# A change to a kernel

A Trainium2 kernel in raw Bass. Each change is traced through the code before it is run; then its result is given, and at the end why.

## The inputs

From the reference program:

~~~python
kernel_name = 'mk_recurrent_d2_jaxref_r8_8e54d6'
~~~

The reference program's inputs, by name, type and shape:

~~~text
L0_attn_x: float32 [4, 512, 128]
L0_attn_w_q: float32 [128, 128]
L0_attn_b_q: float32 [128]
L0_attn_w_k: float32 [128, 128]
L0_attn_b_k: float32 [128]
L0_attn_w_v: float32 [128, 32]
L0_attn_b_v: float32 [32]
L0_attn_rms_q_w: float32 [8]
L0_attn_rms_k_w: float32 [8]
L0_attn_w_o: float32 [128, 128]
L0_attn_b_o: float32 [128]
L0_ffn_gate_w: float32 [128, 8]
L0_ffn_gate_b: float32 [8]
L0_ffn_w1: float32 [8, 128, 512]
L0_ffn_b1: float32 [8, 512]
L0_ffn_w2: float32 [8, 512, 128]
L0_ffn_b2: float32 [8, 128]
L1_attn_ln1_g: float32 [128]
L1_attn_ln1_b: float32 [128]
L1_attn_wq: float32 [128, 128]
L1_attn_bq: float32 [128]
L1_attn_wk: float32 [128, 128]
L1_attn_bk: float32 [128]
L1_attn_wv: float32 [128, 128]
L1_attn_bv: float32 [128]
L1_attn_wproj: float32 [128, 128]
L1_attn_bproj: float32 [128]
L1_attn_ln2_g: float32 [128]
L1_attn_ln2_b: float32 [128]
L1_attn_w1: float32 [128, 512]
L1_attn_b1: float32 [512]
L1_attn_w2: float32 [512, 128]
L1_attn_b2: float32 [128]
L1_ffn_gate_w: float32 [8, 128]
L1_ffn_gate_b: float32 [8]
L1_ffn_expert_bias: float32 [8]
L1_ffn_w1: float32 [8, 128, 512]
L1_ffn_b1: float32 [8, 512]
L1_ffn_w2: float32 [8, 512, 128]
L1_ffn_b2: float32 [8, 128]
~~~

## The kernel

This version passes the check below. Parts that the changes do not touch are left out, as marked.

~~~python
from contextlib import ExitStack
import concourse.bass as bass
import numpy as np
from concourse import mybir
F32 = mybir.dt.float32
BF16 = mybir.dt.bfloat16
ALU = mybir.AluOpType
ACT = mybir.ActivationFunctionType
AX = mybir.AxisListType
P = 128
D = 128
B, T = 4, 512
NT = T // P
NTT = B * NT
H, HD = 16, 8
NU = T // 64
NE, DF = 8, 512
FC = DF // P
WB = 2 * DF + FC + D
NXT = NTT + NE
NG = NXT // 2
# ... lines 22 to 35 left out
    "edges": (("shl", 3 * P), ("edge", 1024)),
}
PERIODS = range(1, 11)
# ... lines 39 to 45 stand in the diff
JOIN_AT = [at(4, 2), at(4, 8), at(5, 4), at(6, 2)]
# ... lines 47 to 53 stand in the diff
    def __call__(self, ins):
        self.n += 1
        ins.then_inc(self.sem, 1)
        self.eng.wait_ge(self.sem, self.n)
    def beside(self, ins):
        self.n += 1
        ins.then_inc(self.sem, 1)
    def meet(self):
        self.eng.wait_ge(self.sem, self.n)
class Bank:
    def __init__(self):
        self.held = None
    def take(self, eng, freed_by, count):
        if self.held is not None:
            eng.wait_ge(*self.held)
        self.held = (freed_by, count)
def flat(t):
    return t[:, :, :].rearrange("p n e -> p (n e)")
def block_kernel(nc, a, out, dbg):
    with ExitStack() as ctx:
# ... lines 74 to 78 left out
        ps_turn = ctx.enter_context(nc.psum_tensor("ps_turn", [P, 2, 512], F32))
        ps_proj = ctx.enter_context(nc.psum_tensor("ps_proj", [P, 2, 512], F32))
        SLOT = [ps_score[:, n, :] for n in range(2)]
        EX, ED, CT, M = ps_turn[:, 0, :], ps_turn[:, 1, :], ps_proj[:, 0, :], ps_proj[:, 1, :]
        blob = {}
        W = {}
        for name, fields in BLOBS.items():
            dt = BF16 if name in ("masks", "edges") else F32
            blob[name] = sb(name, [P, sum(n for _, n in fields)], dt)
            lo = 0
# ... lines 89 to 98 left out
        earlier = W["cnst"][:, 0:P]
# ... lines 100 to 106 left out
        xrT = sb("xrT", [P, B * T])
        q2raw = sb("q2raw", [P, B * T])
        s_out = sb("s_out", [P, NTT * D])
        moe = sb("moe", [P, NTT * D])
        spread = sb("spread", [P, B * T])
        tj = xrT[:, 3 * T:4 * T]
# ... lines 113 to 127 left out
        mstats = sb("mstats", [P, NT, 6])
# ... lines 129 to 204 left out
        hidden = q2raw[:, :].rearrange("p (c n) -> p c n", c=FC)
        x3 = a["x"].rearrange("b (t p) d -> p (b t) d", p=P)
        out3 = out.rearrange("b (t p) d -> p (b t) d", p=P)
# ... lines 208 to 228 left out
        dve_chain = sem("dve_chain")
# ... lines 230 to 243 left out
        j_e = sem("j_tanh")
        j_x = sem("j_joined")
        stored = sem("stored")
# ... lines 247 to 263 left out
        class Experts:
            def __init__(self):
                self.loaded = [sem(f"x_in_ring{n}") for n in range(2)]
                self.turned, self.kept = sem("x_turned"), sem("x_turned_kept")
                self.up, self.biased, self.hidden = sem("x_up"), sem("x_biased"), sem("x_hidden")
                self.down, self.y, self.y_biased = sem("x_down"), sem("x_y"), sem("x_y_biased")
                self.stored = sem("x_stored")
# ... lines 271 to 278 left out
            def store(self, sp, g):
                i = g % NG
                sp.wait_ge(self.y_biased, g + 1)
                sp.dma_start(sorted_y[2 * i * P:2 * (i + 1) * P, :].rearrange("(n p) d -> p n d", p=P),
                             ys[:, 2 * (g % 2):2 * (g % 2) + 2, :]).then_inc(self.stored, 16)
# ... lines 284 to 297 left out
            def pe_down(self, te, g, up_bank):
                te.wait_ge(self.hidden, g + 1)
# ... lines 300 to 310 left out
            def act_hidden(self, ac, g):
                ac.wait_ge(self.biased, 2 * g + 2)
                h_ = hT[:, :, :].rearrange("p n k -> p (n k)")
                nc.scalar.activation(h_, h_, ACT.Gelu if g < NG else ACT.Relu).then_inc(self.hidden, 1)
            def act_out(self, ac, g):
                ac.wait_ge(self.down, g + 1)
                if g >= 2:
                    ac.wait_ge(self.stored, 16 * (g - 1))
                nc.scalar.activation(ys[:, 2 * (g % 2):2 * (g % 2) + 2, :].rearrange("p n k -> p (n k)"),
                                     EX[:, 0:2 * P], ACT.Copy).then_inc(self.y, 1)
            def vec_bias(self, dv, g):
                for n, bank in enumerate((EX, ED)):
                    dv.wait_ge(self.up, 2 * g + n + 1)
                    if n == 0 and g >= 1:
                        dv.wait_ge(self.down, g)
                    nc.vector.tensor_tensor(hT[:, n, :].rearrange("p (c k) -> p c k", c=FC), bank.rearrange("p (c k) -> p c k", c=FC),
                                            b1s[:, 2 * (g % 2) + n, :, None].broadcast_to([P, FC, P]), ALU.add).then_inc(self.biased, 1)
            def pool_bias(self, po, g):
                po.wait_ge(self.y, g + 1)
                po.wait_ge(self.loaded[g % 2], 48 * (g // 2 + 1))
                at_ = slice(2 * (g % 2), 2 * (g % 2) + 2)
                nc.gpsimd.tensor_tensor(ys[:, at_, :], ys[:, at_, :], b2r[:, at_, :], ALU.add).then_inc(self.y_biased, 1)
        ex = Experts()
# ... lines 334 to 366 left out
        class Mlp:
            var, rstd, h = sem("m_var"), sem("m_rstd"), sem("m_h")
            tr, hT, up, act = sem("m_turned"), sem("m_turned_kept"), sem("m_up"), sem("m_hidden")
            b2, dn, out = sem("m_out_bias"), sem("m_down"), sem("m_out")
        f, g1, m1 = First, Second, Mlp
# ... lines 372 to 375 left out
        TILES = (1, 2, 3, 0)
# ... lines 377 to 380 left out
        def halves(m, w):
            lo = 64 * m + 32 * w
            return ((0, lo, 64),) if lo + 64 <= T else ((0, lo, 32), (32, 0, 32))
        def tensor_program(te):
            misc, exb, edb = Bank(), Bank(), Bank()
# ... lines 386 to 419 left out
            def values0(b):
                misc.take(te, f.v, b + 1)
                te.matmul(M[0:64, 0:32], xnT[:, b * T + T - 64:b * T + T], W["L0_wv"], start=True, stop=True)
                te.matmul(M[64:128, 0:32], xnT[:, b * T:b * T + 64], W["L0_wv"], start=True, stop=True)
                for u in range(1, NU):
                    ins = te.matmul(M[:, 32 * u:32 * u + 32], xnT[:, b * T + 64 * u - 64:b * T + 64 * u + 64],
                                    W["L0_wv"], start=True, stop=True)
                ins.then_inc(f.vp, 1)
# ... lines 428 to 474 left out
            def inverse_sum(b):
                te.wait_ge(f.inv, b + 1)
                misc.take(te, f.sinv, b + 1)
                te.matmul(M[:, 0:NT * H], ones[:, :], inv[:, :, :].rearrange("p t h -> p (t h)"), start=True, stop=True).then_inc(f.tot, 1)
            def turn_fitness(b):
                te.wait_ge(f.fit, 2 * b + 2)
                misc.take(te, f.fTs, b + 1)
                te.transpose(M[:, 0:P], fitshift[:, :], ident).then_inc(f.fT, 1)
            def spread_fitness(b):
                te.wait_ge(f.fTs, b + 1)
                misc.take(te, f.q2, b + 1)
                for t in range(NT):
                    ins = te.matmul(M[:, t * P:(t + 1) * P], fsel[:, t, :], fitT[0:64, :], start=True, stop=True)
                ins.then_inc(f.spread, 1)
# ... lines 489 to 542 left out
            def project_out(s, L, b, n):
                te.wait_ge(s.hTs, NT * b + n + 1)
                te.matmul(M[:, P:2 * P], headT[:, :], W[f"L{L}_wo"], start=True, stop=True).then_inc(s.op, 1)
# ... lines 546 to 566 left out
            def values1(b, c):
                misc.take(te, g1.v, 4 * b + 2 * c + 2)
                for m in range(4):
                    lo = b * T + 64 * (4 * c + m)
# ... lines 571 to 603 left out
            def turn_max(b):
                te.wait_ge(g1.mx, NU * (b + 1))
                misc.take(te, g1.shf, b + 1)
                te.transpose(M[:, 0:P], gm[:, b % 2, :], ident).then_inc(g1.shT, 1)
# ... lines 608 to 645 left out
            def mlp_turn(c):
                te.wait_ge(m1.h, NT * (c + 1))
                misc.take(te, m1.hT, c + 1)
                for t in range(NT):
                    ins = te.transpose(M[:, t * P:(t + 1) * P], hx[:, t * D:(t + 1) * D], ident)
                ins.then_inc(m1.tr, 1)
            def mlp_up(c, half):
                place = PLACE["up", 1, c, half]
                te.wait_ge(m1.hT, c + 1)
                slots[place].take(te, m1.act, FC * c + 2 * half + 2)
                for n in range(2):
                    ch = 2 * half + n
                    te.matmul(SLOT[place][:, n * T:(n + 1) * T], W["L1_mw1"][:, ch * P:(ch + 1) * P], hxT[:, :],
                              start=True, stop=True).then_inc(m1.up, 1)
# ... lines 660 to 670 stand in the diff
            project0(0, 1)
            turn_norm(0, 1)
            square_sums(0)
# ... lines 674 to 684 left out
            for p in PERIODS:
                b0, b1, c = p - 1, p - 5, p - 7
                for k in range(STEPS):
# ... lines 688 to 693 stand in the diff
                            turn_back(f, b0 - 1, u // 2 - 1)
                    if 0 <= b1 - 1 < B and u >= 0:
# ... lines 696 to 701 stand in the diff
                        scores1(b1, k)
                    if k == 0:
                        if 0 <= b0 - 2 < B:
# ... lines 705 to 718 stand in the diff
                        if k == 2:
# ... lines 720 to 734 stand in the diff
                        if s == JOIN_AT[n] + 3:
                            gates(1, n)
                        if s - PROJECT_AT[n] in (0, 1):
# ... lines 738 to 748 stand in the diff
                        if k == 5:
                            mlp_turn(c)
                        if k in (6, 7):
# ... lines 752 to 773 left out
        def scalar_program(ac):
            def keep_turned(L, c):
                n = B * L + c
                ac.wait_ge(n_tr, n + 1)
                nc.scalar.activation((xnT, xrT)[L][:, c * T:(c + 1) * T], ED, ACT.Copy).then_inc(n_xT, 1)
# ... lines 779 to 792 left out
            def tanh(b, n):
# ... lines 794 to 797 left out
                nc.scalar.activation(th[:, n % 2, :], SLOT[PLACE["p1", 0, b, n]], ACT.Tanh, scale=0.5).then_inc(f.th, 1)
            def exp(s, L, b, u):
# ... lines 800 to 803 left out
                elif L == 1:
                    ac.wait_ge(f.pv, NU * B)
# ... lines 806 to 822 left out
            def keep_in1(b, z):
# ... lines 824 to 829 left out
                nc.scalar.activation((q32, k32)[z][:, :], M, ACT.Identity, bias=fold[:, z:z + 1],
                                     scale=(float(HD) ** -0.5, 1.0)[z]).then_inc((g1.qe, g1.ke)[z], 1)
            def keep_values1(b, c):
                ac.wait_ge(g1.vp, 2 * b + c + 1)
                if c == 0:
                    if b < 2:
                        ac.wait_ge(g1.clear, b + 1)
                    else:
                        ac.wait_ge(g1.pv, NU * (b - 1))
                for w in range(2):
                    r = slice(64 * w, 64 * w + 64)
                    nc.scalar.activation(v[r, b % 2, 4 * c:4 * c + 4, :].rearrange("p m (h e) -> p m h e", e=18)[:, :, :, 9 * w:9 * w + 8],
# ... lines 842 to 856 stand in the diff
                    nc.scalar.activation(hidden[:, ch, :], SLOT[PLACE["up", 1, c, half]][:, n * T:(n + 1) * T], ACT.Gelu,
                                         bias=fold[:, 4 + ch:5 + ch]).then_inc(m1.act, 1)
            keep_turned(0, 0)
# ... lines 860 to 863 left out
            keep_turned(0, 2)
            keep_turned(0, 3)
            for p in PERIODS:
# ... lines 867 to 872 stand in the diff
                        exp(f, 0, b0 - 1, u)
                    if 0 <= b1 - 1 < B and u >= 0:
                        exp(g1, 1, b1 - 1, u)
                    if 0 <= b0 < B and k < NU:
# ... lines 877 to 882 left out
                    for n in range(B):
                        if s == JOIN_AT[n]:
                            join_tanh(0, n)
                        if s == JOIN_AT[n] + 2:
                            keep_turned(1, n)
                        if s - PROJECT_AT[n] in (0, 1):
                            keep_in1(n, s - PROJECT_AT[n])
# ... lines 890 to 901 left out
                    if 0 <= b1 - 1 < B:
                        if u in (5, 7):
# ... lines 904 to 919 stand in the diff
                        if 0 <= b1 - 1 < B:
                            keep_context(g1, b1 - 1, NT - 1)
        def vector_program(dv):
            st = Steps(dv, dve_chain)
            def norm_stats(L, c):
                if L == 0:
                    dv.wait_ge(x_in[c], 16)
                for t in range(c * NT, (c + 1) * NT):
                    st.beside(nc.vector.bn_stats(stats[:, t, :], x[:, t * D:(t + 1) * D]))
                st.meet()
                for t in range(c * NT, (c + 1) * NT):
                    st.beside(nc.vector.bn_aggr(mv[:, t, :], stats[:, t, :]))
                st.meet()
                v_ = mv[:, c * NT:(c + 1) * NT, 1]
                if L == 0:
                    nc.vector.tensor_scalar(var[:, c, 0, :], v_, LN_EPS, None, ALU.add).then_inc(n_var, 1)
                else:
# ... lines 937 to 939 left out
                    nc.vector.tensor_scalar(var[:, c, 1, :], lnt[:, :], LN_EPS, None, ALU.add).then_inc(n_var, 1)
            def normalise_x(L, c):
                dv.wait_ge(n_rstd, B * L + c + 1)
                if L == 1:
# ... lines 944 to 948 left out
                    for t in range(NT):
                        i = c * NT + t
                        nc.vector.tensor_scalar(xraw[:, t * D:(t + 1) * D], x[:, i * D:(i + 1) * D], mv[:, i, 0:1],
                                                rboth[:, c, t:t + 1], ALU.subtract, ALU.mult).then_inc(n_xr, 1)
                for t in range(NT):
                    i = c * NT + t
                    nc.vector.tensor_scalar(xn[:, i * D:(i + 1) * D], x[:, i * D:(i + 1) * D], mv[:, i, 0:1],
                                            rstd[:, c, 0, t:t + 1], ALU.subtract, ALU.mult).then_inc(n_xn, 1)
# ... lines 957 to 966 left out
            def keep_gates(L):
                dv.wait_ge(n_gp, B * (L + 1))
                bank = (CT, EX)[L][:, 0:P].rearrange("p (t e) -> p t e", e=NE)
                if L == 0:
                    dv.wait_ge(in_["second"], 16)
                    nc.vector.tensor_tensor(gate[:, :, :], bank, W["L0_gb"][:, None, :].broadcast_to([P, NTT, NE]), ALU.add).then_inc(n_gate, 1)
                    dv.wait_ge(n_gate, 1)
                else:
                    nc.vector.tensor_tensor(gate[:, :, :], bank, unscale[:, :, None].broadcast_to([P, NTT, NE]), ALU.mult).then_inc(n_gate, 1)
# ... lines 976 to 993 left out
            def tile_experts(L):
# ... lines 995 to 1003 left out
                st.beside(nc.vector.memset(first8[:, 0:1], 0.0))
                st(nc.vector.tensor_copy(first8[:, 1:NE], tiles8[:, 0:NE - 1]))
                got = running(first8, last8, NE, lambda t_, lo, hi: t_[:, lo:hi])
                st(nc.vector.tensor_tensor(count8[:, :], got[:, :], tiles8[:, :], ALU.add))
                st(nc.vector.tensor_tensor(reached[:, :, :], tile_no[:, :, None].broadcast_to([P, NXT, NE]),
                                           count8[:, None, :].broadcast_to([P, NXT, NE]), ALU.is_ge))
                st(nc.vector.tensor_reduce(expertf[:, :], reached[:, :, :], AX.X, ALU.add))
                nc.vector.tensor_scalar(expert[:, :], expertf[:, :], float(NE - 1), None, ALU.min).then_inc(r_exp, 1)
                return got
            def positions(first):
                st(nc.vector.tensor_scalar(tiles8[:, :], first[:, :], float(P), None, ALU.mult))
                st(nc.vector.tensor_tensor(before_tile[:, :, :], before_tile[:, :, :], tiles8[:, None, :].broadcast_to([P, NTT, NE]), ALU.add))
                st(nc.vector.tensor_tensor(before_tile[:, :, :], before_tile[:, :, :],
                                           ED[:, 0:P].rearrange("p (t e) -> p t e", e=NE), ALU.add))
                st(nc.vector.tensor_tensor(before_tile[:, :, :], before_tile[:, :, :], pick8b[:, :, :], ALU.mult))
# ... lines 1019 to 1037 stand in the diff
                    dv.wait_ge(f.rk, b)
                nc.vector.tensor_scalar(mean, M[:, 0:P], 1.0 / HD, RMS_EPS, ALU.mult, ALU.add).then_inc(f.mean, 1)
            def rms_inverse(b):
                dv.wait_ge(f.root, b + 1)
                st(nc.vector.reciprocal(root, root))
                st(nc.vector.tensor_tensor(rtmp, root, root, ALU.mult))
                st(nc.vector.tensor_tensor(rtmp, rtmp, mean, ALU.mult))
                st(nc.vector.tensor_scalar(rtmp, rtmp, -0.5, 1.5, ALU.mult, ALU.add))
                nc.vector.tensor_tensor(root, root, rtmp, ALU.mult).then_inc(f.rr, 1)
            def normalise(b, z):
                dv.wait_ge((f.rq, f.rk)[z], b + 1)
                full = (qn[b % 2], k32[:, :])[z]
                nc.vector.scalar_tensor_tensor(out=full, in0=(q32, k32)[z][:, :], scalar=rms[:, z:z + 1], in1=M,
                                               op0=ALU.mult, op1=ALU.mult).then_inc((f.qn, f.kn)[z], 1)
                dv.wait_ge((f.qn, f.kn)[z], b + 1)
                if b >= 1:
                    dv.wait_ge(*(q_packed0, k_packed0)[z](b - 1))
                split(dv, st, (qh, kh)[z], full, (f.qpart, f.kpart)[z], 3 * b)
            def reduce0(b, n):
                t, hf = n // 2, n % 2
                dv.wait_ge(f.th, NU * b + n + 1)
                nc.vector.tensor_reduce(gmx[b % 2][:, t, :].rearrange("p (a r) -> p a r", a=2)[:, :, 4 * hf:4 * hf + 4],
                                        SLOT[PLACE["p1", 0, b, n]].rearrange("p (a j k) -> p a j k", a=2, k=P),
                                        AX.X, ALU.max).then_inc(f.mx, 1)
                nc.vector.tensor_reduce(tsum[:, t, :].rearrange("p (a r) -> p a r", a=2)[:, :, 4 * hf:4 * hf + 4],
                                        th[:, n % 2, :].rearrange("p (a j k) -> p a j k", a=2, k=P),
                                        AX.X, ALU.add).then_inc(f.sum, 1)
            def keep_values0(b):
                dv.wait_ge(f.vp, b + 1)
                if b == 0:
                    dv.wait_ge(v0_made, 4)
                if b >= 2:
                    dv.wait_ge(f.pv, NU * (b - 1))
                nc.vector.tensor_tensor(v0[b % 2].rearrange("p u (g e) -> p u g e", e=32)[:, :, :, 0:8],
                                        M[:, 0:256].rearrange("p (u g e) -> p u g e", g=4, e=8),
                                        W["L0_bv"].rearrange("p (g e) -> p g e", e=8)[:, None, :, :].broadcast_to([P, NU, 4, 8]),
                                        ALU.add).then_inc(f.v, 1)
            def inverse(b):
                dv.wait_ge(f.sum, NU * b + NU)
                st(nc.vector.tensor_tensor(inv[:, :, :], tsum[:, :, :], tab_nm[:, :, None].broadcast_to([P, NT, H]), ALU.add))
                st(nc.vector.tensor_scalar(inv[:, :, :], inv[:, :, :], 1.0 / (2 * T), 1.0, ALU.mult, ALU.add))
                nc.vector.reciprocal(inv[:, :, :], inv[:, :, :]).then_inc(f.inv, 1)
            def fitness(b):
                dv.wait_ge(f.tot, b + 1)
                nc.vector.tensor_reduce(sinv[:, :], M[:, 0:NT * H].rearrange("p (t h) -> p h t", h=H), AX.X, ALU.add).then_inc(f.sinv, 1)
                dv.wait_ge(f.sinv, b + 1)
                st(nc.vector.reciprocal(sinv[:, :], sinv[:, :]))
                f_ = fitshift[:, 0:64].rearrange("p (h t) -> p t h", t=NT)
                nc.vector.tensor_tensor(f_, inv[:, :, :], sinv[:, None, :].broadcast_to([P, NT, H]), ALU.mult).then_inc(f.fit, 1)
                dv.wait_ge(f.fit, 2 * b + 1)
                nc.vector.scalar_tensor_tensor(out=fitshift[:, 64:128].rearrange("p (h t) -> p t h", t=NT), in0=gmx[b % 2], scalar=-1.0,
                                               in1=f_, op0=ALU.mult, op1=ALU.mult).then_inc(f.fit, 1)
            def turned_fitness(b):
                dv.wait_ge(f.fT, b + 1)
                nc.vector.tensor_copy(fitT[:, :], M[:, 0:P]).then_inc(f.fTs, 1)
                if b >= 1:
                    dv.wait_ge(f.q2ld, 288 * b)
                dv.wait_ge(f.fTs, b + 1)
                split(dv, st, sh3[64:128], fitT[64:128, :], f.shpart, 3 * b)
            def fit_q(b):
                dv.wait_ge(f.spread, b + 1)
                if b == 0:
                    dv.wait_ge(r_sorted, 16 * NTT)
                nc.vector.tensor_tensor(q2f[:, :], qn[b % 2], M, ALU.mult).then_inc(f.q2, 1)
                dv.wait_ge(f.q2, b + 1)
                split(dv, st, parts2, q2f[:, :], f.q2part, 3 * b)
            def normalise_head(b, t):
# ... lines 1105 to 1110 left out
                nc.vector.tensor_tensor(head[:, :].rearrange("p (g j e) -> p j g e", g=4, e=8), o[:, :, :, 0:8],
                                        wtot[:, :].rearrange("p (j g) -> p j g", g=4)[:, :, :, None].broadcast_to([P, 4, 4, 8]),
                                        ALU.mult).then_inc(f.hd, 1)
            def keep_out0(b, t):
                n = NT * b + t
                dv.wait_ge(f.op, n + 1)
                nc.vector.tensor_tensor(s_out[:, n * D:(n + 1) * D], M[:, P:2 * P], W["L0_bo"], ALU.add).then_inc(f.o, 1)
            def keep_folded():
# ... lines 1119 to 1124 left out
                nc.vector.tensor_scalar(fold[:, 0:1], fold[:, 0:1], float(HD) ** -0.5, None, ALU.mult).then_inc(g1.folded, 1)
            def keep_out_bias():
                dv.wait_ge(g1.fold, 2)
                nc.vector.tensor_tensor(bout[:, :], M[:, 0:D], W["L1_bo"], ALU.add).then_inc(g1.bo, 1)
                dv.wait_ge(g1.bo, 1)
                nc.vector.tensor_copy(fold[:, 3:4], fold[:, 2:3]).then_inc(g1.folded, 1)
            def split_in(b, z):
                dv.wait_ge((g1.qe, g1.ke)[z], b + 1)
                if b >= 1:
                    dv.wait_ge((g1.qld, g1.kld)[z], 192 * b)
                else:
                    dv.wait_ge(*(q_packed0, k_packed0)[z](B - 1))
                split(dv, st, (qh, kh)[z], (q32, k32)[z][:, :], (g1.qpart, g1.kpart)[z], 3 * b)
            def reduce1(b, m):
                dv.wait_ge(g1.sc1, NU * b + m + 1)
                nc.vector.tensor_reduce(gm[:, b % 2, :].rearrange("p (a m r) -> p a m r", a=2, m=NU)[:, :, m, :],
                                        SLOT[PLACE["p1", 1, b, m]].rearrange("p (a r k) -> p a r k", a=2, k=64),
                                        AX.X, ALU.max).then_inc(g1.mx, 1)
            def shift_parts(b):
                dv.wait_ge(g1.shT, b + 1)
                nc.vector.tensor_scalar(shf[:, :], M[:, 0:P], -1.0, None, ALU.mult).then_inc(g1.shf, 1)
                if b >= 1:
                    dv.wait_ge(g1.shst, 16 * b)
                else:
                    dv.wait_ge(f.q2ld, 288 * B)
                dv.wait_ge(g1.shf, b + 1)
                split(dv, st, sh3, shf[:, :], g1.shpart, 3 * b)
            def blend(b, t):
# ... lines 1153 to 1157 left out
                st(nc.vector.tensor_tensor(w_, w_, tab_w[:, t, None, :].broadcast_to([P, H, 2]), ALU.mult))
                if b >= 1 and t == 0:
                    dv.wait_ge(g1.ht, NT * b)
                nc.vector.tensor_tensor(blended[:, t, :, :].rearrange("p a (h e) -> p h a e", e=HD), o[:, :, :, 0:8],
                                        w_[:, :, :, None].broadcast_to([P, H, 2, 8]), ALU.mult).then_inc(g1.bl, 1)
            def keep_out1(b, n):
                dv.wait_ge(g1.op, NT * b + n + 1)
                if n == 0:
# ... lines 1166 to 1177 stand in the diff
                nc.vector.tensor_scalar(mvar[:, :], mmv[:, :, 1], LN_EPS, None, ALU.add).then_inc(m1.var, 1)
            def mlp_norm(c):
                dv.wait_ge(m1.rstd, c + 1)
                if c >= 1:
                    dv.wait_ge(m1.tr, c)
                for t in range(NT):
                    i = c * NT + t
# ... lines 1185 to 1191 stand in the diff
            norm_stats(0, 0)
            norm_stats(0, 1)
            normalise_x(0, 0)
# ... lines 1195 to 1197 left out
            st.beside(nc.vector.tensor_scalar(rms[:, 0:1], W["L0_rms"][:, 0:1], float(1 / np.sqrt(np.float32(HD))), None, ALU.mult))
# ... lines 1199 to 1201 left out
            mean_square(0)
            normalise_x(0, 3)
            rms_inverse(0)
            normalise(0, 0)
            normalise(0, 1)
# ... lines 1207 to 1210 left out
            positions(got)
            keep_out_bias()
            for p in PERIODS:
# ... lines 1214 to 1231 stand in the diff
                        keep_out0(b0 - 2, 2 + k)
                    if 0 <= b1 - 1 < B and u == 6:
# ... lines 1234 to 1267 stand in the diff
                    if s == ROUTE_AT + 1:
                        got = tile_experts(1)
                    if s == ROUTE_AT + 2:
                        positions(got)
                    if 0 <= c < B:
                        if k == 3:
# ... lines 1274 to 1285 stand in the diff
                if L == 0:
                    nc.gpsimd.tensor_tensor(rstd[:, c, 0, :], var[:, c, 0, :], neghalf[:, 0:NT], ALU.pow).then_inc(n_rstd, 1)
                else:
                    nc.gpsimd.tensor_tensor(rstd[:, c, :, :].rearrange("p a t -> p (a t)"), var[:, c, :, :].rearrange("p a t -> p (a t)"),
                                            neghalf[:, :], ALU.pow).then_inc(n_rstd, 1)
            def scatter(L):
                po.wait_ge(n_xn, NTT * (L + 1))
                po.wait_ge(r_pos, L + 1)
                for t in range(NTT):
                    po.indirect_dma_start(out=sorted_x, out_offset=bass.IndirectOffsetOnAxis(ap=pos[:, t:t + 1], axis=0),
                                          in_=xn[:, t * D:(t + 1) * D], in_offset=None).then_inc(r_sorted, 16)
            def gather(L):
                po.wait_ge(ex.stored, 16 * NG * (L + 1))
                for t in range(NTT):
                    po.indirect_dma_start(out=moe[:, t * D:(t + 1) * D], out_offset=None, in_=sorted_y,
                                          in_offset=bass.IndirectOffsetOnAxis(ap=pos[:, t:t + 1], axis=0)).then_inc(back[t // NT], 16)
            def residual(c):
                po.wait_ge(g1.bo, 1)
                po.wait_ge(j_x, c + 1)
                po.wait_ge(n_xn, NTT + NT * (c + 1))
                s4 = s_out[:, c * T:(c + 1) * T].rearrange("p (t d) -> p t d", d=D)
                x4 = xn[:, c * T:(c + 1) * T].rearrange("p (t d) -> p t d", d=D)
                nc.gpsimd.tensor_tensor(s4, x4, bout[:, None, :].broadcast_to([P, NT, D]), ALU.add).then_inc(g1.res, 1)
            def clear_values(z):
                if z == 0:
                    po.wait_ge(f.sc2, NU * 3)
                else:
                    po.wait_ge(f.pv, NU * B)
                po.memset(v[:, z, :, :], 0.0).then_inc(v_clear, 1)
                po.wait_ge(v_clear, 3 * z + 1)
# ... lines 1316 to 1318 left out
                po.wait_ge(v_clear, 3 * z + 3)
                po.sem_inc(g1.clear, 1)
            def mlp_root(c):
                po.wait_ge(m1.var, c + 1)
                nc.gpsimd.tensor_tensor(mrstd[:, :], mvar[:, :], neghalf[:, 0:NT], ALU.pow).then_inc(m1.rstd, 1)
            def mlp_bias(c):
                po.wait_ge(m1.h, NT * (c + 1))
                s4 = s_out[:, c * T:(c + 1) * T].rearrange("p (t d) -> p t d", d=D)
                nc.gpsimd.tensor_tensor(s4, s4, W["L1_mb2"][:, None, :].broadcast_to([P, NT, D]), ALU.add).then_inc(m1.b2, 1)
            po.memset(neghalf[:, :], -0.5).then_inc(made, 1)
            po.memset(ones[:, :], 1.0).then_inc(made, 1)
            po.memset(moe[:, 0:NXT // 2 * D], 0.0).then_inc(made, 1)
            for n in range(2):
                po.memset(v0[n], 0.0).then_inc(v0_made, 1)
            po.wait_ge(v0_made, 2)
            for n in range(2):
                po.memset(v0[n].rearrange("p u (g e) -> p u g e", e=32)[:, :, :, 8], 1.0).then_inc(v0_made, 1)
            po.wait_ge(made, 3)
            for c in range(B):
                root_norm(0, c)
            for h in range(2):
                po.dma_start(sorted_x[h * (NXT // 2) * P:(h + 1) * (NXT // 2) * P, :].rearrange("(n p) d -> p n d", p=P),
                             moe[:, 0:NXT // 2 * D].rearrange("p (n d) -> p n d", d=D)).then_inc(filled, 16)
            pack(po, K0[0], kh, K_TERMS, f.kpart, 0, f.kld0)
            po.wait_ge(filled, 32)
            scatter(0)
            po.wait_ge(g1.folded, 1)
            ln = W["L1_ln"]
            for w_, z in ((W["L1_wqk"], 0), (W["L1_wv"], 0), (W["L1_mw1"], 2)):
                nc.gpsimd.tensor_scalar(w_, w_, ln[:, z:z + 1], None, ALU.mult).then_inc(g1.scaled, 1)
            for p in PERIODS:
# ... lines 1350 to 1358 stand in the diff
                        residual(JOIN[s])
                    if s == at(5, 0):
                        clear_values(0)
                    if s == at(6, 0):
# ... lines 1363 to 1373 stand in the diff
                sp.dma_start(blob[name][:, :], src).then_inc(in_[name], 16)
            def load_x(b):
                sp.dma_start(x[:, b * T:(b + 1) * T].rearrange("p (n d) -> p n d", d=D), x3[:, b * NT:(b + 1) * NT, :]).then_inc(x_in[b], 16)
            def pack0(b, z):
                if b >= 1:
                    sp.wait_ge(*(q_packed0, k_packed0)[z](b - 1))
                if z == 0 and b >= 2:
                    sp.wait_ge(f.sc1, NU * (b - 1))
                if z == 1 and b >= 3:
                    sp.wait_ge(f.sc2, NU * (b - 2))
                pack(sp, (Q0, K0)[z][b], (qh, kh)[z], (Q_TERMS, K_TERMS)[z],
                     (f.qpart, f.kpart)[z], 3 * b, (f.qld, f.kld)[z])
            def pack_fit(b):
                if b >= 1:
                    sp.wait_ge(f.q2ld, 288 * b)
                    sp.wait_ge(f.sc2, NU * b)
# ... lines 1390 to 1403 left out
            def pack_shift(b):
                if b >= 1:
                    sp.wait_ge(g1.shld, 32 * b)
                    sp.wait_ge(g1.sc2, NU * b)
# ... lines 1408 to 1428 left out
            for p in PERIODS:
                b0, b1, c = p - 1, p - 5, p - 7
                for k in range(STEPS):
# ... lines 1432 to 1439 left out
                    if s in FIRST_LOADS:
# ... lines 1441 to 1443 left out
                        ex.load(sp, NG * L)
                        ex.load(sp, NG * L + 1)
                    if s - 2 in GROUP:
                        g = GROUP[s - 2]
                        ex.store(sp, g)
                        if g % NG + 2 < NG:
                            ex.load(sp, g + 2)
                    if 1 <= b0 + 1 < B and k in (6, 7):
                        pack0(b0 + 1, k - 6)
                    if 0 <= b0 < B and k == 10:
# ... lines 1454 to 1465 stand in the diff
            sync_program(sp)
        @block.vector
# ... lines 1468 to 1473 left out
        def _(po):
            gpsimd_program(po)
# ... lines 1476 to 1538 left out
    for L, q, k, v, o in ((0, "w_q", "w_k", "w_v", "w_o"), (1, "wq", "wk", "wv", "wproj")):
# ... lines 1540 to 1573 left out
~~~

## The check

Each version is built for the chip and then run in the instruction-level simulator with its race detector on. The run must end, and the outputs must be finite and agree with the reference within bounds. A version can fail by a data race, a semaphore race, a deadlock, NaN or inf, wrong values, a read of memory that it has not written, or a refusal by the build. The simulator fills memory that was never written with NaN and refuses most reads of bytes that still belong to an earlier tile.

## Change 1, to the kernel above

~~~diff
--- before.py
+++ after.py
@@ -39,7 +39,7 @@
 STEPS = 11
 def at(p, k):
     return STEPS * p + k
-GROUP_AT = [at(1, 6), at(1, 8), at(1, 10), at(2, 1), at(2, 3), at(2, 5), at(2, 7), at(2, 9), at(3, 0), at(3, 2), at(3, 4), at(3, 6),
+GROUP_AT = [at(1, 5), at(1, 7), at(1, 9), at(2, 0), at(2, 2), at(2, 4), at(2, 6), at(2, 8), at(2, 10), at(3, 1), at(3, 3), at(3, 5),
             at(7, 2), at(7, 4), at(7, 6), at(7, 8), at(7, 10), at(8, 1), at(8, 3), at(8, 5), at(8, 7), at(8, 9), at(9, 0), at(9, 2)]
 GROUP = {s: g for g, s in enumerate(GROUP_AT)}
 FIRST_LOADS = {at(1, 2): 0, at(7, 0): 1}
@@ -47,7 +47,6 @@
 JOIN = {s: c for c, s in enumerate(JOIN_AT)}
 PROJECT_AT = [at(4, 5), at(5, 1), at(6, 0), at(7, 0)]
 ROUTE_AT = at(6, 6)
-LAST_JOIN = {at(10, 0): 0, at(10, 1): 1, at(10, 2): 2, at(10, 10): 3}
 class Steps:
     def __init__(self, eng, sem):
         self.eng, self.sem, self.n = eng, sem, 0
@@ -660,11 +659,15 @@
             def mlp_down(c):
                 te.wait_ge(m1.act, FC * (c + 1))
                 misc.take(te, m1.out, c + 1)
+                if c == B - 1:
+                    exb.take(te, m1.out, c + 1)
                 for t in range(NT):
+                    o = (EX if c == B - 1 and t >= 2 else M)[:, t * D:(t + 1) * D]
                     for ch in range(FC):
-                        ins = te.matmul(M[:, t * D:(t + 1) * D], hidden[:, ch, t * P:(t + 1) * P],
+                        ins = te.matmul(o, hidden[:, ch, t * P:(t + 1) * P],
                                         W["L1_mw2"][:, ch * D:(ch + 1) * D], start=(ch == 0), stop=(ch == FC - 1))
-                ins.then_inc(m1.dn, 1)
+                    if t % 2 == 1:
+                        ins.then_inc(m1.dn, 1)
             te.wait_ge(in_["first"], 16)
             turn_norm(0, 0)
             project0(0, 0)
@@ -688,6 +691,13 @@
                     s, u = at(p, k), k - 3
                     if s in GROUP:
                         ex.pe_turn(te, GROUP[s], edb)
+                    if 0 <= b0 < B:
+                        if k == 8:
+                            inverse_sum(b0)
+                        if k == 10:
+                            spread_fitness(b0)
+                    if 0 <= b1 < B and k == 8:
+                        turn_max(b1)
                     if 0 <= b0 - 1 < B and u >= 0:
                         logits0(b0 - 1, u)
                         if u in (3, 5, 7):
@@ -696,6 +706,16 @@
                         logits1(b1 - 1, u)
                         if u in (3, 5, 7):
                             turn_back(g1, b1 - 1, u // 2 - 1)
+                    if 0 <= b0 - 1 < B and u in (4, 6):
+                        project_out(f, 0, b0 - 1, u // 2 - 2)
+                    if 0 <= b0 - 2 < B and k < 2:
+                        project_out(f, 0, b0 - 2, 2 + k)
+                    if 0 <= b1 - 1 < B and u == 6:
+                        project_out(g1, 1, b1 - 1, 0)
+                    if 0 <= b1 - 2 < B and k < 3:
+                        project_out(g1, 1, b1 - 2, 1 + k)
+                    if 0 <= b0 < B and k == 9:
+                        turn_fitness(b0)
                     if 0 <= b0 < B and k < NU:
                         scores0(b0, k)
                     if 0 <= b1 < B and k < NU:
@@ -705,14 +725,6 @@
                             turn_back(f, b0 - 2, 3)
                         if 0 <= b1 - 2 < B:
                             turn_back(g1, b1 - 2, 3)
-                    if 0 <= b0 - 1 < B and u in (4, 6):
-                        project_out(f, 0, b0 - 1, u // 2 - 2)
-                    if 0 <= b0 - 2 < B and k < 2:
-                        project_out(f, 0, b0 - 2, 2 + k)
-                    if 0 <= b1 - 1 < B and u == 6:
-                        project_out(g1, 1, b1 - 1, 0)
-                    if 0 <= b1 - 2 < B and k < 3:
-                        project_out(g1, 1, b1 - 2, 1 + k)
                     if 1 <= b0 + 1 < B:
                         if k < 2:
                             project0(b0 + 1, k)
@@ -720,15 +732,8 @@
                             square_sums(b0 + 1)
                         if k in (4, 5):
                             spread_rms(b0 + 1, k - 4)
-                    if 0 <= b0 < B:
-                        if k == 2:
-                            values0(b0)
-                        if k == 8:
-                            inverse_sum(b0)
-                        if k == 9:
-                            turn_fitness(b0)
-                        if k == 10:
-                            spread_fitness(b0)
+                    if 0 <= b0 < B and k == 3:
+                        values0(b0)
                     for n in range(B):
                         if s == JOIN_AT[n] + 2:
                             turn_norm(1, n)
@@ -738,11 +743,8 @@
                             project1(n, s - PROJECT_AT[n])
                     if s == ROUTE_AT + 1:
                         count_routes(1)
-                    if 0 <= b1 < B:
-                        if k in (2, 4):
-                            values1(b1, k // 2 - 1)
-                        if k == 8:
-                            turn_max(b1)
+                    if 0 <= b1 < B and k in (2, 4):
+                        values1(b1, k // 2 - 1)
                     if s in GROUP:
                         ex.pe_up(te, GROUP[s], exb, edb)
                     if 0 <= c < B:
@@ -842,15 +844,15 @@
                                          M[r, :].rearrange("p (m h e) -> p m h e", m=4, e=HD), ACT.Copy).then_inc(g1.v, 1)
             def join_tanh(L, c):
                 ac.wait_ge(back[c], 16 * NT * (L + 1))
-                if L + c > 0:
-                    ac.wait_ge(j_x, B * L + c)
-                nc.scalar.activation(tj, moe[:, c * T:(c + 1) * T], ACT.Tanh, scale=(1.0, 0.5)[L]).then_inc(j_e, 1)
+                if c > 0 or L == 1:
+                    ac.wait_ge(j_x, c if L == 0 else B)
+                nc.scalar.activation(tj if L == 0 else xrT[:, c * T:(c + 1) * T], moe[:, c * T:(c + 1) * T], ACT.Tanh, scale=(1.0, 0.5)[L]).then_inc(j_e, 1)
             def mlp_keep_turned(c):
                 ac.wait_ge(m1.tr, c + 1)
                 nc.scalar.activation(hxT[:, :], M, ACT.Copy).then_inc(m1.hT, 1)
             def mlp_hidden(c, half):
                 if c >= 1 and half == 0:
-                    ac.wait_ge(m1.dn, c)
+                    ac.wait_ge(m1.dn, 2 * c)
                 for n in range(2):
                     ch = 2 * half + n
                     ac.wait_ge(m1.up, FC * c + ch + 1)
@@ -867,6 +869,8 @@
                 b0, b1, c = p - 1, p - 5, p - 7
                 for k in range(STEPS):
                     s, u = at(p, k), k - 3
+                    if s - 2 in GROUP:
+                        ex.act_out(ac, GROUP[s - 2])
                     if s in GROUP:
                         ex.act_turn(ac, GROUP[s])
                     if 0 <= b0 - 1 < B and u >= 0:
@@ -904,16 +908,15 @@
                             keep_head(g1, b1 - 1, u // 2 - 2)
                         if u in (2, 4, 6):
                             keep_context(g1, b1 - 1, u // 2 - 1)
-                    if s in GROUP:
-                        ex.act_hidden(ac, GROUP[s])
                     if 0 <= b0 - 2 < B and k == 0:
                         keep_head(f, b0 - 2, 3)
                     if 0 <= b1 - 2 < B and k in (0, 1):
                         keep_head(g1, b1 - 2, 2 + k)
                     if s - 1 in GROUP:
-                        ex.act_out(ac, GROUP[s - 1])
-                    if s in LAST_JOIN:
-                        join_tanh(1, LAST_JOIN[s])
+                        ex.act_hidden(ac, GROUP[s - 1])
+                    if s == at(10, 0):
+                        for n in range(B):
+                            join_tanh(1, n)
                     if k == STEPS - 1:
                         if 0 <= b0 - 1 < B:
                             keep_context(f, b0 - 1, NT - 1)
@@ -1019,19 +1022,30 @@
                 st(nc.vector.tensor_reduce(posf[:, :], before_tile[:, :, :], AX.X, ALU.add))
                 nc.vector.tensor_copy(pos[:, :], posf[:, :]).then_inc(r_pos, 1)
             def join(L, c):
-                y, s_, x_ = (z[:, c * T:(c + 1) * T] for z in (moe, s_out, x))
+                y, s_, x_, t_ = (z[:, c * T:(c + 1) * T] for z in (moe, s_out, x, xrT))
                 dv.wait_ge(j_e, B * L + c + 1)
                 if L == 0:
                     dv.wait_ge(f.o, NT * (c + 1))
-                else:
-                    dv.wait_ge(m1.out, c + 1)
-                st(nc.vector.scalar_tensor_tensor(out=y, in0=tj, scalar=1.0, in1=y, op0=ALU.add, op1=ALU.mult))
-                st(nc.vector.tensor_tensor(y, y, s_, ALU.mult))
-                if L == 0:
+                    st(nc.vector.scalar_tensor_tensor(out=y, in0=tj, scalar=1.0, in1=y, op0=ALU.add, op1=ALU.mult))
+                    st(nc.vector.tensor_tensor(y, y, s_, ALU.mult))
                     nc.vector.tensor_tensor(x_, x_, y, ALU.add).then_inc(j_x, 1)
                 else:
-                    nc.vector.scalar_tensor_tensor(out=x_, in0=y, scalar=0.5, in1=x_, op0=ALU.mult, op1=ALU.add).then_inc(j_x, 1)
+                    dv.wait_ge(*((m1.out, c + 1) if c < B - 1 else (m1.b2, B)))
+                    st(nc.vector.scalar_tensor_tensor(out=y, in0=t_, scalar=1.0, in1=y, op0=ALU.add, op1=ALU.mult))
+                    st(nc.vector.tensor_tensor(s_, y, s_, ALU.mult))
+                    ins = nc.vector.scalar_tensor_tensor(out=x_, in0=s_, scalar=0.5, in1=x_, op0=ALU.mult, op1=ALU.add)
+                    if c == B - 1:
+                        st(ins)
+                        return
+                    ins.then_inc(j_x, 1)
                 dv.wait_ge(j_x, B * L + c + 1)
+            def last_out():
+                for h in range(2):
+                    lo = (B - 1) * T + h * 2 * D
+                    dv.wait_ge(m1.dn, 2 * B - 1 + h)
+                    st(nc.vector.scalar_tensor_tensor(out=s_out[:, lo:lo + 2 * D], in0=(M, EX)[h][:, h * 2 * D:(h + 1) * 2 * D], scalar=0.5,
+                                                      in1=moe[:, lo:lo + 2 * D], op0=ALU.mult, op1=ALU.mult))
+                    nc.vector.tensor_tensor(x[:, lo:lo + 2 * D], x[:, lo:lo + 2 * D], s_out[:, lo:lo + 2 * D], ALU.add).then_inc(j_x, 1)
             def mean_square(b):
                 dv.wait_ge(f.ss, b + 1)
                 if b >= 1:
@@ -1166,12 +1180,9 @@
                     dv.wait_ge(g1.res, b + 1)
                 i = NT * b + TILES[n]
                 nc.vector.tensor_tensor(s_out[:, i * D:(i + 1) * D], s_out[:, i * D:(i + 1) * D], M[:, P:2 * P], ALU.add).then_inc(g1.o, 1)
+                dv.wait_ge(g1.o, NT * b + n + 1)
+                st(nc.vector.bn_stats(mstats[:, TILES[n], :], s_out[:, i * D:(i + 1) * D]))
             def mlp_stats(c):
-                dv.wait_ge(g1.o, NT * (c + 1))
-                for t in range(NT):
-                    i = c * NT + t
-                    st.beside(nc.vector.bn_stats(mstats[:, t, :], s_out[:, i * D:(i + 1) * D]))
-                st.meet()
                 for t in range(NT):
                     st.beside(nc.vector.bn_aggr(mmv[:, t, :], mstats[:, t, :]))
                 st.meet()
@@ -1185,7 +1196,7 @@
                     nc.vector.tensor_scalar(hx[:, t * D:(t + 1) * D], s_out[:, i * D:(i + 1) * D], mmv[:, t, 0:1],
                                             mrstd[:, t:t + 1], ALU.subtract, ALU.mult).then_inc(m1.h, 1)
             def mlp_out(c):
-                dv.wait_ge(m1.dn, c + 1)
+                dv.wait_ge(m1.dn, 2 * c + 2)
                 dv.wait_ge(m1.b2, c + 1)
                 nc.vector.tensor_tensor(s_out[:, c * T:(c + 1) * T], s_out[:, c * T:(c + 1) * T], M, ALU.add).then_inc(m1.out, 1)
             dv.wait_ge(made, 3)
@@ -1214,18 +1225,33 @@
                 b0, b1, c = p - 1, p - 5, p - 7
                 for k in range(STEPS):
                     s, u = at(p, k), k - 3
+                    if s - 1 in GROUP:
+                        ex.vec_bias(dv, GROUP[s - 1])
+                    if 1 <= b0 + 1 < B:
+                        if k == 3:
+                            mean_square(b0 + 1)
+                        if k == 4:
+                            rms_inverse(b0 + 1)
+                        if k in (5, 6):
+                            normalise(b0 + 1, k - 5)
+                    if 0 <= b0 < B and k == 4:
+                        keep_values0(b0)
+                    for n in range(B):
+                        if s - PROJECT_AT[n] in (1, 2):
+                            split_in(n, s - PROJECT_AT[n] - 1)
+                    if 0 <= c < B - 1 and k == 10:
+                        mlp_out(c)
+                    if 0 <= b0 < B:
+                        if k == 8:
+                            fitness(b0)
+                        if k == 10:
+                            fit_q(b0)
+                    if 0 <= b1 < B and k == 8:
+                        shift_parts(b1)
                     if 0 <= b0 - 1 < B and u in (3, 5, 7):
                         normalise_head(b0 - 1, u // 2 - 1)
-                    if 0 <= b0 - 2 < B and k == 0:
-                        normalise_head(b0 - 2, 3)
                     if 0 <= b1 - 1 < B and u in (3, 5, 7):
                         blend(b1 - 1, u // 2 - 1)
-                    if 0 <= b1 - 2 < B and k == 0:
-                        blend(b1 - 2, 3)
-                    if 0 <= b0 < B and k < NU:
-                        reduce0(b0, k)
-                    if 0 <= b1 < B and k < NU:
-                        reduce1(b1, k)
                     if 0 <= b0 - 1 < B and u in (4, 6):
                         keep_out0(b0 - 1, u // 2 - 2)
                     if 0 <= b0 - 2 < B and k < 2:
@@ -1234,34 +1260,24 @@
                         keep_out1(b1 - 1, 0)
                     if 0 <= b1 - 2 < B and k < 3:
                         keep_out1(b1 - 2, 1 + k)
-                    if 1 <= b0 + 1 < B:
-                        if k == 2:
-                            mean_square(b0 + 1)
-                        if k == 3:
-                            rms_inverse(b0 + 1)
-                        if k in (4, 5):
-                            normalise(b0 + 1, k - 4)
-                    if 0 <= b0 < B:
-                        if k == 2:
-                            keep_values0(b0)
-                        if k == 7:
-                            inverse(b0)
-                        if k == 8:
-                            fitness(b0)
-                        if k == 9:
-                            turned_fitness(b0)
-                        if k == 10:
-                            fit_q(b0)
-                    if 0 <= b1 < B and k == 8:
-                        shift_parts(b1)
+                    if 0 <= b0 < B and k == 9:
+                        turned_fitness(b0)
+                    if 0 <= b0 - 2 < B and k == 0:
+                        normalise_head(b0 - 2, 3)
+                    if 0 <= b1 - 2 < B and k == 0:
+                        blend(b1 - 2, 3)
+                    if 0 <= b0 < B and k < NU:
+                        reduce0(b0, k)
+                    if 0 <= b1 < B and k < NU:
+                        reduce1(b1, k)
+                    if 0 <= b0 < B and k == 7:
+                        inverse(b0)
                     for n in range(B):
                         if s == JOIN_AT[n]:
                             join(0, n)
                             norm_stats(1, n)
                         if s == JOIN_AT[n] + 1:
                             normalise_x(1, n)
-                        if s - PROJECT_AT[n] in (1, 2):
-                            split_in(n, s - PROJECT_AT[n] - 1)
                     if s == ROUTE_AT:
                         keep_gates(1)
                         pick_expert(1)
@@ -1274,12 +1290,10 @@
                             mlp_stats(c)
                         if k == 4:
                             mlp_norm(c)
-                        if k == 9:
-                            mlp_out(c)
-                    if s in GROUP:
-                        ex.vec_bias(dv, GROUP[s])
-                    if s in LAST_JOIN:
-                        join(1, LAST_JOIN[s])
+                    if s == at(10, 4):
+                        for n in range(B):
+                            join(1, n)
+                        last_out()
         def gpsimd_program(po):
             def root_norm(L, c):
                 po.wait_ge(n_var, B * L + c + 1)
@@ -1350,9 +1364,12 @@
                 c = p - 7
                 for k in range(STEPS):
                     s = at(p, k)
-                    if s - 1 in GROUP:
-                        ex.pool_bias(po, GROUP[s - 1])
-                    if s - 1 == GROUP_AT[NG - 1]:
+                    if 0 <= c < B and k == 3:
+                        mlp_root(c)
+                        mlp_bias(c)
+                    if s - 2 in GROUP:
+                        ex.pool_bias(po, GROUP[s - 2])
+                    if s - 2 == GROUP_AT[NG - 1]:
                         gather(0)
                     if s in JOIN:
                         root_norm(1, JOIN[s])
@@ -1363,11 +1380,8 @@
                         clear_values(1)
                     if s == ROUTE_AT + 2:
                         scatter(1)
-                    if s - 1 == GROUP_AT[2 * NG - 1]:
+                    if s - 2 == GROUP_AT[2 * NG - 1]:
                         gather(1)
-                    if 0 <= c < B and k == 3:
-                        mlp_root(c)
-                        mlp_bias(c)
         def sync_program(sp):
             def load_blob(name):
                 src = a[name].bitcast(BF16) if name in ("masks", "edges") else a[name]
@@ -1454,12 +1468,15 @@
                         pack_fit(b0)
                     if 0 <= b1 < B and k == 10:
                         pack_shift(b1)
-                    if s in LAST_JOIN:
-                        n = LAST_JOIN[s]
-                        sp.wait_ge(j_x, B + n + 1)
-                        sp.dma_start(out3[:, n * NT:(n + 1) * NT, :],
-                                     x[:, n * T:(n + 1) * T].rearrange("p (n d) -> p n d", d=D)).then_inc(stored, 16)
-            sp.wait_ge(stored, 16 * B)
+            for n in range(B - 1):
+                sp.wait_ge(j_x, B + n + 1)
+                sp.dma_start(out3[:, n * NT:(n + 1) * NT, :],
+                             x[:, n * T:(n + 1) * T].rearrange("p (n d) -> p n d", d=D)).then_inc(stored, 16)
+            for h in range(2):
+                lo = (B - 1) * NT + 2 * h
+                sp.wait_ge(j_x, 2 * B + h)
+                sp.dma_start(out3[:, lo:lo + 2, :], x[:, lo * D:(lo + 2) * D].rearrange("p (n d) -> p n d", d=D)).then_inc(stored, 16)
+            sp.wait_ge(stored, 16 * (B + 1))
             sp.wait_ge(ex.stored, 32 * NG)
         @block.sync
         def _(sp):
~~~

### Trace

1. Hunks in order.
 - `GROUP_AT`: the first twelve entries move one step earlier; `LAST_JOIN` goes.
 - `mlp_down`: for c=3, tiles 2 and 3 go to EX; `m1.dn` rises twice per c.
 - Tensor loop: misc (bank M) users are reordered; `values0` moves from k=2 to k=3.
 - Scalar: `join_tanh(1,c)` writes its own xrT quarter; `mlp_hidden` waits `2 * c`; `act_out` moves to s+2 and `act_hidden` to s+1; all four late joins sit at (10,0).
 - Vector: `join` is split, `last_out` is new, `bn_stats` moves into `keep_out1`, the step is reordered, `vec_bias` moves to s+1.
 - Pool: `mlp_root`/`mlp_bias` come first; `pool_bias` and `gather` move to s+2.
 - Sync: stores move after the loop, five in number.

2. Group schedule. With STEPS=11 the new entries are 16, 18, 20, 22, …, 32, 34, 36, 38: twelve values, two apart. Group g at s has `pe_turn`/`pe_up` at s, `vec_bias` and `act_hidden` at s+1, `act_out`, `pool_bias` and `store` at s+2. ACT at s+2 issues `act_out(g)` ahead of `act_turn(g+1)`, so a wait of `pe_up(g+1)` on `y` is served. The `pe_down` call stands in left-out lines. It waits `hidden`, now produced at ACT step s+1, so a call at the end of PE step s+1 fits; a call at step s could deadlock. The printed lines do not show which.

3. Ring depth. `act_out(g)` waits `stored` at 16(g-1), so groups through g-2. `store(g-2)` is issued on SP at that group's own s+2, which is step s of g, and `pool_bias(g-2)` at the same step. `load(g+2)` follows `store(g)` at s+2, while `pe_turn(g+2)` comes at s+4. No circle here.

4. Could Pool's new order block? At k=3, `mlp_bias(c)` waits `m1.h`, raised by Vector at k=4. The only `pool_bias` behind it in that step is p=8, group 17 at (8,1). While Pool stalls, SP stalls in `store(17)`. Vector through (8,4) needs `vec_bias(18)`, hence `up` of 18, hence load 18, which SP issued at (8,1) after `store(16)`. `act_out(17)` waits only for group 15's store. Load 19 is wanted at (8,5). Vector reaches `mlp_norm` and Pool is released.

5. M takes, p ≤ 4. PE, among others: k2 `square_sums`, k3 `values0`, k4 and k5 `spread_rms`, k8 `inverse_sum`, k9 `turn_fitness`, k10 `spread_fitness`. Vector: k3 `mean_square`, k4 `rms_inverse` then `keep_values0`, k5 and k6 `normalise`, k8 `fitness`, k9 `turned_fitness`, k10 `fit_q`. For these, both orders agree. Is `rms_inverse` at k4 stuck behind `keep_values0`? It needs `f.root`, which needs `f.mean` from k3, and not the values bank. `spread_rms` then takes the bank after `f.v`, raised at k4.

6. Could a root on ACT at k=2 wait too long for `f.mean`, now at Vector k=3? Vector must first finish `reduce0(b0,2)`, needing `tanh(b0,2)`. The tanh condition `0 <= b0 < B and k < NU` precedes left-out lines 877-882; if the root stands there, tanh has already been issued. The root's own line is left out.

7. Periods 5 to 9. `turn_max(b1)` at k8 is served by `shift_parts` at k8. `mlp_out(c)` is now at the head of Vector's k10. A conflict with `turned_fitness` at k9 would need b0<4 and c≥0 together, p≤4 against p≥7: impossible. `keep_out1(b1-1,0)` at k9 stays ahead of `mlp_out`.

8. `project_out` moved before `turn_back(...,3)` at k=0. PE: project 2 (f) or 1 (g1), then the turn. Vector matches: `keep_out0`/`keep_out1` now precede `normalise_head(...,3)` and `blend(...,3)`. `project_out` itself prints no `misc.take`; how M[:, P:2P] is protected, and which bank `turn_back` uses, is left out. The orders on the two engines remain compatible, and at k8 and k10 the bank users served by `fitness`, `shift_parts` and `fit_q` precede the turns on both engines.

9. `mstats`. `keep_out1(b,n)` writes slot TILES[n], after `dv.wait_ge(g1.o, NT * b + n + 1)`, and `st` waits. For b=0: slot 1 at (6,9), then 2, 3, 0 at (7,0) to (7,2); `mlp_stats(0)` reads all four at (7,3). Slot 1 is rewritten at (7,9), after `st.meet()`. All four are written before the read.

10. `m1.dn`. Increments come at t=1 and t=3, giving 2, 4, 6 after c=0..2, then 7 and 8. `mlp_out` waits 2, 4, 6; `mlp_hidden` waits 2, 4, 6; `last_out` waits `2 * B - 1 + h`, 7 and 8. `m1.out` stops at 3, while `misc` and `exb` are held to 4, but c=3 is the last printed taker.

11. Is EX free? `exb.take` waits on its recorded holder, last set by group 23 at (9,2) or later; exact record left out. M is ps_proj half 1, EX is ps_turn half 0. Vector reads M at dn=7 while PE writes EX: different banks, as the Trainium skill's PSUM page asks. Tiles 2 and 3 use columns 256 to 511 in each place, matching `h * 2 * D`. Each tile's accumulation closes before the next starts.

12. Late joins. `join_tanh(1,c)` waits `j_x` ≥ 4, so the old tj reads in `join(0,·)` are done, and `back[c]`, which follows routing and thus the layer-1 xrT gate reads. Each c owns a quarter, so dropping the wait on each later join removes no needed order. Vector's (10,4) block stands after `mlp_norm(3)`. `join(1,3)` waits `m1.b2` ≥ 4; Pool gets `m1.h`=16 from that `mlp_norm`. Vector then blocks in `last_out` on dn=7, and PE's last chain needs ACT and hx only.

13. Arithmetic for c=3. y=(t+1)·moe stays in moe; s_=y·(residual+bias), and x gains half. `last_out` forms 0.5·down·y into s_out and adds it. The sum equals the former formula. Every reuse of s_out passes through `st`. `scalar_tensor_tensor` has one PSUM input and one SBUF input, which the PSUM page permits.

14. Stores. `j_x` runs 4, 5, 6, 7, then 8 and 9; SP waits 5, 6, 7, 8, 9. Five stores raise `stored` to 80 = `16 * (B + 1)`, waited only as a total.

15. Weighing. No printed line leads to a failure. The open risks are a deadlock through the unseen `pe_down` or root placement, then a bank conflict around `project_out`. The riskiest new access is `last_out` reading M while PE fills EX, closed by `dv.wait_ge(m1.dn, 2 * B - 1 + h)` and the separate bank. The forecast is a pass.

Verdict before the run: it passes the check (chance of passing: 71 in 100).

### Result

The version passed the check. It also gave the right result on a Trainium2 chip.

## Why change 1 passed

A near version failed with a data race:

~~~text
PsumBankConflict: PSUM bank conflict (core 0): DVE READ(ps_proj) and the earlier PE WRITE(ps_proj) both use PSUM bank 7, partitions 0-31, and nothing orders them: the earlier instruction is PE instruction #5472 and engine DVE is only synchronized with PE instructions through #5464.
Prior Instruction I-10156 :  PE Matmult out=[dt.float32@ps_proj_set+896:[[1024, 128], [1, 128]]] in=[dt.float32@third_set+1560:[[1827, 128], [1, 128]], dt.float32@q2raw_set+1920:[[2048, 128], [1, 128]]] start_tensor_calc=False stop_tensor_calc=True tile_size=(128, 128) tile_position=(0, 0)  update:S[m_down]++1
[cut]
~~~

From that version to this one:

~~~diff
--- before.py
+++ after.py
@@ -660,7 +660,10 @@
                 te.wait_ge(m1.act, FC * (c + 1))
                 misc.take(te, m1.out, c + 1)
+                if c == B - 1:
+                    exb.take(te, m1.out, c + 1)
                 for t in range(NT):
+                    o = (EX if c == B - 1 and t >= 2 else M)[:, t * D:(t + 1) * D]
                     for ch in range(FC):
-                        ins = te.matmul(M[:, t * D:(t + 1) * D], hidden[:, ch, t * P:(t + 1) * P],
+                        ins = te.matmul(o, hidden[:, ch, t * P:(t + 1) * P],
                                         W["L1_mw2"][:, ch * D:(ch + 1) * D], start=(ch == 0), stop=(ch == FC - 1))
                     if t % 2 == 1:
@@ -1041,5 +1044,5 @@
                     lo = (B - 1) * T + h * 2 * D
                     dv.wait_ge(m1.dn, 2 * B - 1 + h)
-                    st(nc.vector.scalar_tensor_tensor(out=s_out[:, lo:lo + 2 * D], in0=M[:, h * 2 * D:(h + 1) * 2 * D], scalar=0.5,
+                    st(nc.vector.scalar_tensor_tensor(out=s_out[:, lo:lo + 2 * D], in0=(M, EX)[h][:, h * 2 * D:(h + 1) * 2 * D], scalar=0.5,
                                                       in1=moe[:, lo:lo + 2 * D], op0=ALU.mult, op1=ALU.mult))
                     nc.vector.tensor_tensor(x[:, lo:lo + 2 * D], x[:, lo:lo + 2 * D], s_out[:, lo:lo + 2 * D], ALU.add).then_inc(j_x, 1)
~~~

The easiest place to break was the split of the last down projection. PE signals `m1.dn` after tile 1 and goes straight on to tiles 2 and 3, while Vector starts `last_out` as soon as the count is 7. The rule, from the PSUM skill page and the message alike, is that two engines may not use one bank and quadrant at once unless something orders them; disjoint columns do not help.

The line that keeps it right is `o = (EX if c == B - 1 and t >= 2 else M)[:, t * D:(t + 1) * D]`, with `(M, EX)[h]` on the reading side. `M` is half of `ps_proj`, `EX` half of `ps_turn`, and each half is one 2 KiB bank.

The near version kept all four tiles in `M`. Its message names the matmul at `ps_proj_set+896`, which is column 384 of `M`, with `q2raw_set+1920`, chunk 3 of tile 3. DVE was synchronized only through #5464; the eight matmuls to #5472 are four chunks each of tiles 2 and 3. The DVE read is therefore likely the h=0 read of columns 0 to 255. `exb.take(te, m1.out, c + 1)` makes PE wait on EX's previous recorded holder.

The trace in hindsight. The forecast was right, and step 11 decided it: Vector reads M at count 7 while PE writes EX, in another bank. Step 3 is false where it says `store(g-2)` is issued at "step s of g": with groups two steps apart, that group's s+2 is step s of g-1, one group earlier, so its conclusion stands. The counts of steps 10 and 14 recompute: 2, 4, 6, 7, 8 for `m1.dn`, and 80 for `stored`. Step 2 (the `pe_down` call), step 6 (the root), step 8 (`project_out` and the turns) and step 11 (EX's last holder) rested on left-out lines. The pass settles these doubts for the simulator, and the separate chip run gave the right result.

To carry over. When a consumer on another engine is released after part of a matmul sequence, check that the matmuls still to come write another PSUM bank or quadrant than the one it reads, unless something orders them after its read; other columns of the same bank and quadrant are not enough.
